# A change to a kernel

A Trainium2 kernel in raw Bass. Each change is traced through the code before it is run; then its result is given, and at the end why.

## The inputs

From the reference program:

~~~python
kernel_name = 'mk_gnn_preln_d2_gnn_r8_4cfd62'
~~~

The reference program's inputs, by name, type and shape:

~~~text
x: float32 [6250, 128]
src: int32 [200000]
dst: int32 [200000]
edge_attr_64: float32 [200000, 64]
edge_weight: float32 [200000]
L0_gnn_We1: float32 [64, 128]
L0_gnn_be1: float32 [128]
L0_gnn_We2: float32 [128, 128]
L0_gnn_be2: float32 [128]
L0_gnn_Wt: float32 [1, 128]
L0_gnn_bt: float32 [128]
L0_gnn_Wn1: float32 [256, 128]
L0_gnn_bn1: float32 [128]
L0_gnn_Wn2: float32 [128, 128]
L0_gnn_bn2: float32 [128]
L1_gnn_W1: float32 [128, 128]
L1_gnn_b1: float32 [128]
L1_gnn_W2: float32 [128, 128]
L1_gnn_b2: float32 [128]
~~~

## The kernel

This version passes the check below. Parts that the changes do not touch are left out, as marked.

~~~python
from contextlib import ExitStack
import concourse.bass as bass
from concourse import mybir
F32 = mybir.dt.float32
F32R = mybir.dt.float32r
BF16 = mybir.dt.bfloat16
F16 = mybir.dt.float16
I32 = mybir.dt.int32
ALU = mybir.AluOpType
ACT = mybir.ActivationFunctionType
AX = mybir.AxisListType
P = 128
D = 128
K_EDGE = 64
N_NODES = 6250
N_EDGES = 200000
EPS = 1e-5
NT = -(-N_NODES // P)
GT = 7
NG = NT // GT
N_PAD = NT * P
assert NG * GT == NT
TB = 4
BLK = TB * P
RING = 4
NPAIR = -(-N_EDGES // (2 * BLK * RING)) * RING
NBODY = NPAIR // RING
NB = 2 * NPAIR
NTILE = NB * TB
E_PAD = NTILE * P
W_LOG2 = 6
W = 1 << W_LOG2
ACC = N_PAD + W
NBP = 98
NBJ = NB // NBP
assert NBP * NBJ == NB
MAX_SWEEPS = N_PAD // W + 1
FULL_TILES = N_EDGES // P
TAIL = N_EDGES % P
assert TAIL in (0, 32, 64, 96)
CW = 10
CK = CW * NT
CB = 4
NCB = 28
NWIN = CB * NCB
C_NODES = NWIN * CW
assert CK <= 512 and NWIN <= P and NCB < NBODY
ROUND = 1.5 * 2.0 ** 23
VISIT = 512
assert VISIT > NB
NP3 = 3
ZK = NP3 * NP3
def gnn_program(nc, x, ea, ew, src, src_tiles, dst_tiles, dst_blocks, We1, be1, We2, be2, Wt, bt, Wn1, bn1, Wn2, bn2,
                W1, b1, W2, b2, out):
    ctx = ExitStack()
    with ctx:
        def sb(name, shape, dt=F32):
            return ctx.enter_context(nc.sbuf_tensor(name, shape, dt))
        def sem(name):
            return ctx.enter_context(nc.semaphore(name))
        def dram(name, shape, dt=F32):
            return nc.dram_tensor(name, shape, dt, kind="Internal").ap()
        table0 = dram("table0", (N_PAD, D))
        table1 = dram("table1", (N_PAD, D))
# ... lines 65 to 68 left out
        xs = sb("xs", [P, NT, D])
        nodes = sb("nodes", [P, NT, D])
# ... lines 71 to 73 left out
        half = sb("half", [P, NT])
        var = sb("var", [P, NT])
        rstd = sb("rstd", [P, NT])
        shift = sb("shift", [P, NT])
# ... lines 78 to 90 left out
        wt_f = sb("wt_f", [ZK, D])
        wt_p = sb("wt_p", [ZK, NP3, D], BF16)
# ... lines 93 to 95 left out
        EC = E_PAD // P
        sizes = [EC, NP3 * EC // 2, RING * BLK, RING * BLK, 2 * BLK]
        arena = sb("arena", [P, sum(sizes)])
        cuts = [sum(sizes[:i]) for i in range(len(sizes) + 1)]
        ew_f, ew_p, ea_s, ew_s, hid = (arena[:, a:b] for a, b in zip(cuts, cuts[1:]))
        ew_p = ew_p.bitcast(BF16).rearrange("p (i c) -> p i c", i=NP3)
# ... lines 102 to 104 left out
        src_t, src_b, key, rel_add = (arena[:, i * NTILE:(i + 1) * NTILE] for i in range(4))
        src_i = rel_add.bitcast(I32)
        c_sums = arena[:, 4 * NTILE:4 * NTILE + NT * CB * CW].rearrange("p (a n) -> p a n", a=NT)
        assert 4 * NTILE + NT * CB * CW <= sum(sizes)
# ... lines 109 to 121 left out
        win_off = sb("win_off", [P, NWIN])
        iota_b = sb("iota_b", [P, P], F16)
        iota_k = sb("iota_k", [P, CK], F16)
        zeros = sb("zeros", [1, CK], BF16)
        hot_src = sb("hot_src", [P, TB, P], BF16)
        hot_key = sb("hot_key", [P, TB, CK], BF16)
        rel = sb("rel", [P, NTILE])
        idx = sb("idx", [P, RING, 2 * TB], I32)
        rows = sb("rows", [P, RING, 2, TB, D])
        tw = sb("tw", [P, 2, BLK])
        ef = sb("ef", [P, 2, BLK])
        msg = sb("msg", [P, 2, TB, D])
        stage, stage2 = (a[:, :, :].rearrange("p q c -> p (q c)")[:, 0:GT * D].rearrange("p (t d) -> p t d", t=GT)
                         for a in (tw, ef))
        dst_b = rows[:, :, :, :, :].rearrange("p u q t d -> p (u q t d)")[0:NBP, 0:NBJ * BLK].bitcast(I32)\
            .rearrange("p (j c) -> p j c", j=NBJ)
        msg_flat = msg[:, :, :, :].rearrange("p q t d -> p (q t d)")
        meets, meets2 = msg_flat[:, 0:NB], msg_flat[:, NB:2 * NB]
        cand_row, span_row = meets[0:1, :], meets2[0:1, :].bitcast(I32)
        hot = sb("hot", [P, 2, TB, W], F32R)
        BANK = 512
        ps = ctx.enter_context(nc.psum_tensor("ps", [P, 8 * BANK], F32))
# ... lines 144 to 147 left out
        p_agg = ps[:, 7 * BANK:7 * BANK + 4 * W].rearrange("p (q s w) -> p q s w", q=2, s=2)
        p_iota = ps[:, 7 * BANK + 4 * W:7 * BANK + 5 * W]
        p_c = [ps[:, q * BANK:q * BANK + CK] for q in (0, 1)]
        p_cs = ps[:, 2 * BANK:2 * BANK + CB * CW]
        p_turn = ps[:, 0:GT * D].rearrange("p (t d) -> p t d", t=GT)
        p_prod = ps[:, 2 * BANK:2 * BANK + GT * D].rearrange("p (t d) -> p t d", t=GT)
        ident = sb("ident", [P, P])
# ... lines 155 to 177 left out
        table1_stored = sem("table1_stored")
        in_loaded = [sem(f"in_loaded{u}") for u in range(RING)]
        idx_loaded = [sem(f"idx_loaded{u}") for u in range(RING)]
        gathered = [[sem(f"gathered{u}{q}") for q in (0, 1)] for u in range(RING)]
        pairs_begun = sem("pairs_begun")
        slot_free = sem("slot_free")
# ... lines 184 to 194 left out
        hot_made = sem("hot_made")
# ... lines 196 to 205 left out
        normed1 = sem("normed1")
        staged1 = sem("staged1")
        turned1 = sem("turned1")
        acc1_made = sem("acc1_made")
        idx1_loaded = [sem(f"idx1_loaded{u}") for u in range(RING)]
        gathered1 = [[sem(f"gathered1{u}{q}") for q in (0, 1)] for u in range(RING)]
        slot1_free = sem("slot1_free")
        hot1_made = sem("hot1_made")
        acc1_added = sem("acc1_added")
# ... lines 215 to 218 left out
        c_hot = sem("c_hot")
        c_hot_free = sem("c_hot_free")
        c_built = sem("c_built")
        c_moved = sem("c_moved")
        c_done = sem("c_done")
        c_added = sem("c_added")
# ... lines 225 to 229 left out
        N_PARAMS = 16
        block = ctx.enter_context(nc.Block())
        def load_params(engine):
            return (engine.value_load(params[0:1, 0:1], min_val=1, max_val=MAX_SWEEPS),
                    engine.value_load(params[0:1, 1:2], min_val=0, max_val=NBODY - NCB - 1),
                    engine.value_load(params[0:1, 2:3], min_val=NCB + 1, max_val=MAX_SWEEPS * NBODY),
                    engine.value_load(params[0:1, 3:4], min_val=NCB + 1, max_val=NBODY))
        def body_at(start, b):
            return nc.s_assert_within(start + b, 0, NBODY - 1,
                                      skip_runtime_bounds_check_because="b ends at NBODY - start")
        def group(ap, g):
            return ap[:, bass.ds(g * GT, GT)]
        def acc_group(g, which=0):
            v = acc[:, which, 0:N_PAD].rearrange("f (p t) -> f t p", t=NT)
            return v[:, bass.ds(g * GT, GT), :]
        @block.sync
        def _(sp):
# ... lines 247 to 291 left out
            with sp.Fori(0, sweeps) as s:
                with sp.Fori(0, NBODY) as b:
                    for u in range(RING):
# ... lines 295 to 300 left out
                        sp.dma_start(ew_s[:, u, :, :], ew_v[:, bass.ds(pair, 1), :, :].rearrange("k a q c -> k (a q) c"))\
                          .then_inc(in_loaded[u], 16)
            sp.wait_ge(acc_added, sweeps * NB)
            sp.dma_start(src_i, src_tiles).then_inc(src_loaded, 16)
            sp.dma_start(count_n[:, :], acc[0:1, 1, 0:N_PAD].rearrange("a (p t) -> a p t", t=NT)).then_inc(counts_moved, 16)
            t1 = table1.rearrange("(p t) d -> p t d", t=NT)
            with sp.Fori(0, NG) as g:
                sp.wait_ge(normed1, g + 1)
                sp.dma_start(t1[:, bass.ds(g * GT, GT), :], nodes[:, bass.ds(g * GT, GT), :]).then_inc(table1_stored, 16)
# ... lines 310 to 326 left out
        def _(pool):
            pool.memset(ident[:, :], 0.0).then_inc(consts_made, 1)
            pool.memset(ones[:, :].bitcast(F32), 1.0).then_inc(consts_made, 1)
            pool.iota(iota_s[:, :], pattern=[[1, W]], base=0, channel_multiplier=0,
                      allow_small_or_imprecise_dtypes=True).then_inc(consts_made, 1)
            for to, pattern, base, step in ((iota_b, [[1, P]], 0, 0), (iota_k, [[1, CK]], 0, 0),
                                            (blk_up, [[1, NB]], 1, 0), (blk_down, [[-1, NB]], NB, 0),
                                            (win_low, [[0, 1]], 0, CW), (win_off, [[CK, NWIN]], 0, 0)):
                pool.iota(to[:, :], pattern=pattern, base=base, channel_multiplier=step,
                          allow_small_or_imprecise_dtypes=True).then_inc(consts_made, 1)
            pool.memset(zeros[:, :], 0.0).then_inc(consts_made, 1)
            pool.wait_ge(consts_made, 10)
            pool.affine_select(out=ident[:, :], in_=ident[:, :], compare_op=ALU.not_equal, fill=1.0,
                               base=0, pattern=[[-1, P]], channel_multiplier=1).then_inc(consts_made, 1)
            pool.wait_ge(sweeps_made, 1)
            sweeps, start, total, bodies = load_params(pool)
            def gathers(table, loaded, free, landed, times):
                with pool.Fori(0, times) as b:
                    for u in range(RING):
                        pool.wait_ge(free, b * RING + u + 1)
                        pool.wait_ge(loaded[u], b * 16 + 16)
                        pool.sem_inc(pairs_begun, 1)
                        for q in (0, 1):
                            for t in range(TB):
                                at = q * TB + t
                                pool.indirect_dma_start(
                                    rows[:, u, q, t, :], None, table,
                                    bass.IndirectOffsetOnAxis(ap=idx[:, u, at:at + 1], axis=0))\
                                    .then_inc(landed[u][q], 16)
            pool.wait_ge(table0_stored, 16 * NG)
            gathers(table0, idx_loaded, slot_free, gathered, sweeps * NBODY)
            pool.wait_ge(table1_stored, 16 * NG)
            gathers(table1, idx1_loaded, slot1_free, gathered1, total)
        @block.scalar
        def _(act):
            def root(which):
                act.wait_ge(var_made, which)
                act.activation(var[:, :], var[:, :], ACT.Sqrt).then_inc(root_made, 1)
# ... lines 365 to 377 left out
            def sigmoid(q, n):
                act.wait_ge(z_done, n)
                act.activation(tw[:, q, :], p_z, ACT.Sigmoid, bias=bt_c).then_inc(tw_made, 1)
            def hidden(q, n):
                act.wait_ge(hid_mm, n)
                act.activation(hid[:, q, :], p_hid[q], ACT.Relu, bias=be1_c).then_inc(hid_made, 1)
            def message(q, n):
                act.wait_ge(pre_made, n)
                m = msg[:, q, :, :].rearrange("p t d -> p (t d)")
                act.activation(m, m, ACT.Relu).then_inc(msg_made, 1)
            def pair_step(b, u, first):
                n = b * (2 * RING) + 2 * u
                if not first:
                    act.wait_ge(ef_made, n)
                sigmoid(0, n + 1)
                hidden(0, n + 1)
                if not first:
                    message(0, n - 1)
                hidden(1, n + 2)
                sigmoid(1, n + 2)
                if not first:
                    message(1, n)
# ... lines 400 to 406 left out
            message(1, sweeps * NB)
            act.wait_ge(acc_added, sweeps * NB)
            with act.Fori(0, NG) as g:
                act.wait_ge(upd_mm, g + 1)
                act.activation(stage, acc_group(g), ACT.Copy).then_inc(acc_staged, 1)
            root(2)
            act.wait_ge(stats_made, 2)
            with act.Fori(0, NG) as g:
                for u in range(GT):
                    t = g * GT + u
                    i = act.activation(nodes[:, bass.ds(t, 1), :].rearrange("p a d -> p (a d)"),
                                       xs[:, bass.ds(t, 1), :].rearrange("p a d -> p (a d)"), ACT.Relu,
                                       bias=shift[:, bass.ds(t, 1)], scale=rstd[:, bass.ds(t, 1)])
                i.then_inc(normed1, 1)
            c_to = c_sums.rearrange("p a (i n) -> p i n a", i=CB)
            with act.Fori(0, NCB) as k:
                act.wait_ge(c_done, k + 1)
                for i in range(CB):
                    act.wait_ge(c_built, k * CB + i + 1)
                    act.activation(c_to[:, i, :, :], p_c[i % 2].rearrange("p (n a) -> p n a", a=NT), ACT.Copy)\
                       .then_inc(c_moved, 1)
            with act.Fori(0, NG) as g:
                act.wait_ge(hid2_mm, g + 1)
                act.wait_ge(out_mm, g + 1)
                act.activation(stage, p_turn, ACT.Relu, bias=b1_c).then_inc(hid2_made, 1)
        @block.tensor
        def _(pe):
# ... lines 434 to 450 left out
            def weight_product(u, q):
                pe.matmul(p_z, wt9[:, :], ew_s[:, u, q, :], start=True, stop=True).then_inc(z_done, 1)
            def hidden_product(u, q):
                k = slice(q * K_EDGE, (q + 1) * K_EDGE)
                pe.matmul(p_hid[q], we1[k, :], ea_s[k, u, :], start=True, stop=True).then_inc(hid_mm, 1)
            def edge_product(q, n):
                pe.wait_ge(hid_made, n)
                pe.matmul(p_ef[q], we2[:, :], hid[:, q, :], start=True, stop=True).then_inc(ef_mm, 1)
            def message_product(q, n):
                pe.wait_ge(ef_made, n)
                for t in range(TB):
                    i = pe.matmul(p_pre[q][:, t * D:(t + 1) * D], ef[:, q, t * P:(t + 1) * P], wn1b[:, :],
                                  start=True, stop=True)
                i.then_inc(pre_mm, 1)
            def aggregate(n):
                pe.wait_ge(msg_made, n)
                pe.wait_ge(hot_made, n)
                for q in (0, 1):
                    for t in range(TB):
                        pe.matmul(p_agg[:, q, 0, :], msg[:, q, t, :], hot_f[:, q, t, :],
                                  start=(t == 0), stop=(t == TB - 1))
                    for t in range(TB):
                        i = pe.matmul(p_agg[:, q, 1, :], ones[:, :], hot[:, q, t, :],
                                      start=(t == 0), stop=(t == TB - 1))
                i.then_inc(agg_mm, 1)
# ... lines 476 to 504 left out
            with pe.Fori(0, NG) as g:
                pe.wait_ge(staged1, g + 1)
                pe.wait_ge(acc1_made, g + 1)
                for u in range(GT):
                    i = pe.transpose(p_turn[:, u, :], stage2[:, u, :], ident[:, :])
                i.then_inc(turned1, 1)
            pe.sem_inc(slot1_free, RING)
            pe.sem_inc(c_done, 1)
            def sum_rows(b, u):
                n = b * (2 * RING) + 2 * u
                pe.wait_ge(hot1_made, n + 2)
                for q in (0, 1):
                    pe.wait_ge(gathered1[u][q], b * (16 * TB) + 16 * TB)
                    for t in range(TB):
                        i = pe.matmul(p_agg[:, q, 0, :], rows[:, u, q, t, :], hot_f[:, q, t, :],
                                      start=(t == 0), stop=(t == TB - 1))
                i.then_inc(slot1_free, 1)
            tiles = pe.alloc_register("tiles")
            pe.reg_mov(tiles, 0)
            def count_window(k, i):
                entry = pe.value_load(win_row[0:1, bass.ds(k + i * NCB, 1)], min_val=0, max_val=VISIT * VISIT - 1)
                visits = nc.s_assert_within(entry // VISIT, 1, NB, skip_runtime_bounds_check_because="the entry's form")
                pe.wait_ge(c_moved, k * CB + i + 1)
                pe.matmul(p_c[i % 2], zeros[:, 0:P], zeros[:, :], start=True, stop=False, skip_group_check=True)
                with pe.Fori(0, visits):
                    used = pe.snap(tiles, min_val=0, max_val=NWIN * NTILE)
                    for t in range(TB):
                        pe.wait_ge(c_hot, used + (t + 1))
                        pe.matmul(p_c[i % 2], hot_src[:, t, :], hot_key[:, t, :], start=False, stop=True,
                                  skip_group_check=True).then_inc(c_hot_free, 1)
                    pe.reg_add(tiles, tiles, TB)
                pe.matmul(p_c[i % 2], zeros[:, 0:P], zeros[:, :], start=False, stop=True, skip_group_check=True)\
                  .then_inc(c_built, 1)
            pe.wait_ge(win_loaded, 16)
            pe.wait_ge(normed1, NG)
            with pe.Fori(0, NCB) as k:
                for i in range(CB):
                    count_window(k, i)
                    sum_rows(k, i)
                pe.wait_ge(c_moved, k * CB + CB + 2)
                pe.wait_ge(c_added, k + 1)
                for a in range(NT):
                    i = pe.matmul(p_cs, nodes[:, a, :], c_sums[:, a, :], start=(a == 0), stop=(a == NT - 1))
                i.then_inc(c_done, 1)
            with pe.Fori(NCB, total) as b:
                for u in range(RING):
                    sum_rows(b, u)
            pe.wait_ge(acc1_added, total * (2 * RING))
            pe.sem_inc(out_mm, 1)
            with pe.Fori(0, NG) as g:
# ... lines 555 to 564 left out
        def _(dve):
            step = [0]
            def chain(instruction):
                step[0] += 1
                return instruction.then_inc(dve_chain, 1)
            def settle():
                dve.wait_ge(dve_chain, step[0])
# ... lines 572 to 574 left out
            chain(dve.tensor_reduce(least[:, :], dst_b, AX.X, ALU.min))
            dve.tensor_reduce(great[:, :], dst_b, AX.X, ALU.max).then_inc(base_made, 2)
            dve.wait_ge(ew_loaded, 16)
            dve.wait_ge(params_loaded, 16 * N_PARAMS)
            for whole, parts in ((ew_f, ew_p), (wt_f[:, :], wt_p[:, :, :])):
                for i in range(NP3):
                    last = dve.tensor_copy(parts[:, i, :], whole)
                    if i < NP3 - 1:
                        chain(last)
                        settle()
                        chain(dve.tensor_tensor(whole, whole, parts[:, i, :], ALU.subtract))
                        settle()
                last.then_inc(ew_split, 1)
            def layer_norm_scales(which):
                m_even, s_even, m_odd, s_odd = (stats[:, :, i] for i in (1, 2, 4, 5))
                chain(dve.tensor_tensor(mean[:, :], m_even, m_odd, ALU.add))
                chain(dve.tensor_tensor(half[:, :], m_even, m_odd, ALU.subtract))
                chain(dve.tensor_tensor(var[:, :], s_even, s_odd, ALU.add))
                settle()
                chain(dve.tensor_scalar(mean[:, :], mean[:, :], 0.5, None, ALU.mult))
                chain(dve.tensor_scalar(half[:, :], half[:, :], 0.5, None, ALU.mult))
                settle()
                chain(dve.tensor_tensor(half[:, :], half[:, :], half[:, :], ALU.mult))
                settle()
                chain(dve.scalar_tensor_tensor(out=var[:, :], in0=var[:, :], scalar=1.0 / D, in1=half[:, :],
                                               op0=ALU.mult, op1=ALU.add))
                settle()
                dve.tensor_scalar(var[:, :], var[:, :], EPS, None, ALU.add).then_inc(var_made, 1)
                dve.wait_ge(root_made, which)
                chain(dve.reciprocal(rstd[:, :], var[:, :]))
                settle()
                dve.scalar_tensor_tensor(out=shift[:, :], in0=mean[:, :], scalar=-1.0, in1=rstd[:, :],
                                         op0=ALU.mult, op1=ALU.mult).then_inc(stats_made, 1)
# ... lines 608 to 673 left out
            def first_windows():
                chain(dve.tensor_copy(base_now[:, :], base_all[0:1, :]))
                chain(dve.tensor_tensor(rel[:, :].rearrange("p (n t) -> p n t", t=TB),
                                        dst_t[:, :].rearrange("p (n t) -> p n t", t=TB),
                                        base_all[:, :].rearrange("p (n a) -> p n a", a=1).to_broadcast([P, NB, TB]),
                                        ALU.subtract))
                settle()
                chain(dve.memset(rel[:, FULL_TILES + (TAIL > 0):NTILE], -float(2 * N_PAD)))
                if TAIL:
                    chain(dve.memset(rel[TAIL:P, FULL_TILES:FULL_TILES + 1], -float(2 * N_PAD)))
                settle()
            def next_windows(done, n):
                dve.tensor_scalar(rel[:, :], rel[:, :], float(W), None, ALU.subtract).then_inc(done, 1)
                dve.tensor_scalar(base_now[:, :], base_now[:, :], W, N_PAD, ALU.add, ALU.min).then_inc(done, 1)
                dve.wait_ge(done, n * 2 + 2)
                dve.sem_inc(windows_moved, 1)
            iota_t = p_iota.rearrange("p (a w) -> p a w", a=1).to_broadcast([P, TB, W])
            def one_hot(b, u, q):
                at = b * (RING * 2 * TB) + (2 * u + q) * TB
                r = rel[:, bass.ds(at, TB)].rearrange("p (t a) -> p t a", a=1).to_broadcast([P, TB, W])
                return dve.tensor_tensor(hot[:, q, :, :], iota_t, r, ALU.is_equal)
            first_windows()
            dve.sem_inc(slot_free, RING)
            def window_base(blk):
                return dve.value_load(base_now[0:1, bass.ds(blk, 1)], min_val=0, max_val=N_PAD)
            def add_sums(total, blk, pairs):
                starts = [window_base(blk + q) for q in (0, 1)]
                dve.wait_ge(agg_mm, pairs)
                for q, at in enumerate(starts):
                    to = acc[:, :, bass.ds(at, W)]
                    dve.wait_ge(acc_added, total + q)
                    dve.tensor_tensor(to, p_agg[:, q, :, :], to, ALU.add).then_inc(acc_added, 1)
            def pair_step(s, b, u, first):
                total = s * NB + b * (2 * RING) + 2 * u
                for q in (0, 1):
                    dve.wait_ge(ef_mm, total + q + 1)
                    dve.wait_ge(tw_made, total + q + 1)
                    dve.scalar_tensor_tensor(out=ef[:, q, :], in0=p_ef[q], scalar=be2_c, in1=tw[:, q, :],
                                             op0=ALU.add, op1=ALU.mult).then_inc(ef_made, 1)
                if not first:
                    add_sums(total - 2, b * (2 * RING) + 2 * u - 2, s * NPAIR + b * RING + u)
                for q in (0, 1):
                    one_hot(b, u, q).then_inc(hot_made, 1)
                for q in (0, 1):
                    dve.wait_ge(pre_mm, total + q + 1)
                    dve.wait_ge(gathered[u][q], (s * NBODY + b) * (16 * TB) + 16 * TB)
                    dve.tensor_tensor(msg[:, q, :, :].rearrange("p t d -> p (t d)"), p_pre[q],
                                      rows[:, u, q, :, :].rearrange("p t d -> p (t d)"), ALU.add)\
# ... lines 722 to 736 left out
            with dve.Fori(0, NG) as g:
# ... lines 738 to 749 left out
                i.then_inc(x1_stats, 1)
            dve.wait_ge(x1_stats, NG)
            layer_norm_scales(2)
            dve.sem_inc(acc1_made, 1)
            with dve.Fori(0, NG) as g:
                dve.wait_ge(normed1, g + 1)
                dve.tensor_copy(stage2, group(nodes, g)).then_inc(staged1, 1)
                dve.wait_ge(turned1, g + 1)
                dve.tensor_copy(acc_group(g), p_turn).then_inc(acc1_made, 1)
            first_windows()
            dve.wait_ge(acc1_made, NG + 1)
            def add_sums1(batches, total, blk, pairs):
                starts = [window_base(blk + q) for q in (0, 1)]
                dve.wait_ge(c_added, batches)
                dve.wait_ge(slot1_free, pairs + RING)
                for q, at in enumerate(starts):
                    to = acc[:, 0, bass.ds(at, W)]
                    dve.wait_ge(acc1_added, total + q)
                    dve.tensor_tensor(to, p_agg[:, q, 0, :], to, ALU.add).then_inc(acc1_added, 1)
            def pair_step1(n, b, u, batches):
                for q in (0, 1):
                    one_hot(b, u, q).then_inc(hot1_made, 1)
                add_sums1(batches, n * (2 * RING) + 2 * u, b * (2 * RING) + 2 * u, n * RING + u + 1)
# ... lines 773 to 792 left out
            tiles = dve.alloc_register("tiles")
            dve.reg_mov(tiles, 0)
            def window_hots(k, i):
                win = k + i * NCB
                entry = dve.value_load(win_row[0:1, bass.ds(win, 1)], min_val=0, max_val=VISIT * VISIT - 1)
                first = entry % VISIT
                visits = nc.s_assert_within(entry // VISIT, 1, NB, skip_runtime_bounds_check_because="the entry's form")
                with dve.Fori(0, visits) as v:
                    blk = nc.s_assert_within(first + v, 0, NB - 1,
                                             skip_runtime_bounds_check_because="the last block is below NB")
                    made = dve.snap(tiles, min_val=0, max_val=NWIN * NTILE)
                    for t in range(TB):
                        at = blk * TB + t
                        dve.wait_ge(c_hot_free, made + (t + 1))
                        dve.tensor_scalar(hot_src[:, t, :], iota_b[:, :], src_b[:, bass.ds(at, 1)], None, ALU.is_equal)
                        dve.tensor_scalar(hot_key[:, t, :], iota_k[:, :], win_off[:, bass.ds(win, 1)],
                                          key[:, bass.ds(at, 1)], ALU.add, ALU.is_equal).then_inc(c_hot, 1)
                    dve.reg_add(tiles, tiles, TB)
            dve.wait_ge(win_loaded, 16)
            dve.sem_inc(c_hot_free, TB)
# ... lines 813 to 815 left out
            with dve.Fori(0, NCB) as k:
                at = body_at(start, k)
                for i in range(CB):
                    window_hots(k, i)
                    pair_step1(k, at, i, k + 1)
                dve.wait_ge(c_done, k + 2)
                dve.wait_ge(acc1_added, k * (2 * RING) + 2 * RING)
                to = acc_c[:, bass.ds(k, 1), :, :].rearrange("p a i n -> p (a i) n")
                dve.tensor_tensor(to, p_cs.rearrange("p (i n) -> p i n", i=CB), to, ALU.add).then_inc(c_added, 1)
            with dve.Fori(NCB, bodies) as b:
                for u in range(RING):
                    pair_step1(b, body_at(start, b), u, NCB + 1)
            with dve.If(sweeps > 1):
                body = dve.alloc_register("body")
                dve.reg_mov(body, bodies)
                with dve.Fori(1, sweeps) as s:
                    done = dve.snap(body, min_val=0, max_val=MAX_SWEEPS * NBODY)
                    dve.wait_ge(acc1_added, done * (2 * RING))
                    next_windows(rel1_made, s - 1)
                    with dve.Fori(0, bodies) as b:
                        done = dve.snap(body, min_val=0, max_val=MAX_SWEEPS * NBODY)
                        for u in range(RING):
                            pair_step1(done, body_at(start, b), u, NCB + 1)
# ... lines 839 to 848 left out
def kernel(x, src, dst, edge_attr_64, edge_weight, **w):
# ... lines 850 to 873 left out
    args = {k: nc.dram_tensor(f"in_{k}", a.shape, mybir.dt.from_np(a.dtype), kind="ExternalInput").ap()
            for k, a in arrays.items()}
    out = nc.dram_tensor("out", (P, NT * D), F32, kind="ExternalOutput").ap()
# ... lines 877 to 880 left out
~~~

## The check

Each version is built for the chip and then run in the instruction-level simulator with its race detector on. The run must end, and the outputs must be finite and agree with the reference within bounds. A version can fail by a data race, a semaphore race, a deadlock, NaN or inf, wrong values, a read of memory that it has not written, or a refusal by the build. The simulator fills memory that was never written with NaN and refuses most reads of bytes that still belong to an earlier tile.

## Change 1, to the kernel above

~~~diff
--- before.py
+++ after.py
@@ -40,6 +40,7 @@
 assert TAIL in (0, 32, 64, 96)
 CW = 10
 CK = CW * NT
+CHB = 2
 CB = 4
 NCB = 28
 NWIN = CB * NCB
@@ -61,7 +62,7 @@
         def dram(name, shape, dt=F32):
             return nc.dram_tensor(name, shape, dt, kind="Internal").ap()
         table0 = dram("table0", (N_PAD, D))
-        table1 = dram("table1", (N_PAD, D))
+        table1 = dram("table1", (N_PAD, NP3 * D), BF16)
         ew_rows = dram("ew_rows", (ZK, E_PAD), BF16)
         base_d = dram("base_d", (NB,), I32)
         great_d = dram("great_d", (NB,), I32)
@@ -94,18 +95,25 @@
         ones = sb("ones", [P, P], F32R)
         iota_s = sb("iota_s", [P, W])
         EC = E_PAD // P
+        CROW = CB * CW
+        HOT = CHB * TB * (P + CK) // 2
         sizes = [EC, NP3 * EC // 2, RING * BLK, RING * BLK, 2 * BLK]
-        arena = sb("arena", [P, sum(sizes)])
+        arena = sb("arena", [P, max(sum(sizes), 2 * NTILE + 2 * NT * CROW + HOT)])
         cuts = [sum(sizes[:i]) for i in range(len(sizes) + 1)]
         ew_f, ew_p, ea_s, ew_s, hid = (arena[:, a:b] for a, b in zip(cuts, cuts[1:]))
         ew_p = ew_p.bitcast(BF16).rearrange("p (i c) -> p i c", i=NP3)
         ea_s = ea_s.rearrange("p (u c) -> p u c", u=RING)
         ew_s = ew_s[0:ZK, :].bitcast(BF16).rearrange("p (u q c) -> p u q c", u=RING, q=2)
         hid = hid.rearrange("p (q c) -> p q c", q=2)
-        src_t, src_b, key, rel_add = (arena[:, i * NTILE:(i + 1) * NTILE] for i in range(4))
+        src_b, key, src_t, rel_add = (arena[:, i * NTILE:(i + 1) * NTILE] for i in range(4))
         src_i = rel_add.bitcast(I32)
-        c_sums = arena[:, 4 * NTILE:4 * NTILE + NT * CB * CW].rearrange("p (a n) -> p a n", a=NT)
-        assert 4 * NTILE + NT * CB * CW <= sum(sizes)
+        at = 2 * NTILE
+        c_sums = [arena[:, at + j * NT * CROW:at + (j + 1) * NT * CROW].rearrange("p (a n) -> p a n", a=NT) for j in (0, 1)]
+        at += 2 * NT * CROW
+        hot_src = arena[:, at:at + CHB * TB * P // 2].bitcast(BF16).rearrange("p (h t c) -> p h t c", h=CHB, t=TB)
+        at += CHB * TB * P // 2
+        hot_key = arena[:, at:at + CHB * TB * CK // 2].bitcast(BF16).rearrange("p (h t c) -> p h t c", h=CHB, t=TB)
+        c_rows = sb("c_rows", [CROW, D])
         dst_t = sb("dst_t", [P, NTILE], I32)
         least = sb("least", [NBP, NBJ], I32)
         great = sb("great", [NBP, NBJ], I32)
@@ -123,22 +131,26 @@
         iota_b = sb("iota_b", [P, P], F16)
         iota_k = sb("iota_k", [P, CK], F16)
         zeros = sb("zeros", [1, CK], BF16)
-        hot_src = sb("hot_src", [P, TB, P], BF16)
-        hot_key = sb("hot_key", [P, TB, CK], BF16)
         rel = sb("rel", [P, NTILE])
         idx = sb("idx", [P, RING, 2 * TB], I32)
-        rows = sb("rows", [P, RING, 2, TB, D])
-        tw = sb("tw", [P, 2, BLK])
+        RROW = RING * 2 * TB * D
+        big = sb("big", [P, RROW * NP3 // 2])
+        assert RROW * NP3 // 2 == RROW + 2 * TB * D + 2 * BLK
+        rows = big[:, 0:RROW].rearrange("p (u q t d) -> p u q t d", u=RING, q=2, t=TB)
+        msg_flat = big[:, RROW:RROW + 2 * TB * D]
+        msg = msg_flat.rearrange("p (q t d) -> p q t d", q=2, t=TB)
+        tw = big[:, RROW + 2 * TB * D:RROW + 2 * TB * D + 2 * BLK].rearrange("p (q c) -> p q c", q=2)
+        rows1 = big[:, :].bitcast(BF16).rearrange("p (u q t i d) -> p u q t i d", u=RING, q=2, t=TB, i=NP3)
+        parts = big[:, 0:2 * GT * D * NP3 // 2].bitcast(BF16).rearrange("p (s t i d) -> p s t i d", s=2, t=GT, i=NP3)
+        left = big[:, GT * D * NP3:GT * D * NP3 + GT * D].rearrange("p (t d) -> p t d", t=GT)
         ef = sb("ef", [P, 2, BLK])
-        msg = sb("msg", [P, 2, TB, D])
-        stage, stage2 = (a[:, :, :].rearrange("p q c -> p (q c)")[:, 0:GT * D].rearrange("p (t d) -> p t d", t=GT)
-                         for a in (tw, ef))
-        dst_b = rows[:, :, :, :, :].rearrange("p u q t d -> p (u q t d)")[0:NBP, 0:NBJ * BLK].bitcast(I32)\
-            .rearrange("p (j c) -> p j c", j=NBJ)
-        msg_flat = msg[:, :, :, :].rearrange("p q t d -> p (q t d)")
+        stage, stage2 = (a.rearrange("p q c -> p (q c)")[:, 0:GT * D].rearrange("p (t d) -> p t d", t=GT)
+                         for a in (tw, ef[:, :, :]))
+        dst_b = big[0:NBP, 0:NBJ * BLK].bitcast(I32).rearrange("p (j c) -> p j c", j=NBJ)
         meets, meets2 = msg_flat[:, 0:NB], msg_flat[:, NB:2 * NB]
         cand_row, span_row = meets[0:1, :], meets2[0:1, :].bitcast(I32)
         hot = sb("hot", [P, 2, TB, W], F32R)
+        hot1 = sb("hot1", [P, 2, TB, W], BF16)
         BANK = 512
         ps = ctx.enter_context(nc.psum_tensor("ps", [P, 8 * BANK], F32))
         p_hid = [ps[:, q * BANK:(q + 1) * BANK] for q in (0, 1)]
@@ -148,7 +160,8 @@
         p_agg = ps[:, 7 * BANK:7 * BANK + 4 * W].rearrange("p (q s w) -> p q s w", q=2, s=2)
         p_iota = ps[:, 7 * BANK + 4 * W:7 * BANK + 5 * W]
         p_c = [ps[:, q * BANK:q * BANK + CK] for q in (0, 1)]
-        p_cs = ps[:, 2 * BANK:2 * BANK + CB * CW]
+        p_cs = ps[0:CROW, 2 * BANK:2 * BANK + D]
+        p_cst = ps[:, 3 * BANK:3 * BANK + CROW]
         p_turn = ps[:, 0:GT * D].rearrange("p (t d) -> p t d", t=GT)
         p_prod = ps[:, 2 * BANK:2 * BANK + GT * D].rearrange("p (t d) -> p t d", t=GT)
         ident = sb("ident", [P, P])
@@ -218,9 +231,15 @@
         src_loaded = sem("src_loaded")
         c_hot = sem("c_hot")
         c_hot_free = sem("c_hot_free")
+        visits_begun = sem("visits_begun")
         c_built = sem("c_built")
         c_moved = sem("c_moved")
         c_done = sem("c_done")
+        c_staged = sem("c_staged")
+        c_turned = sem("c_turned")
+        parts_first = sem("parts_first")
+        parts_chain = sem("parts_chain")
+        parts_made = sem("parts_made")
         c_added = sem("c_added")
         hid2_mm = sem("hid2_mm")
         hid2_made = sem("hid2_made")
@@ -304,9 +323,11 @@
             sp.dma_start(src_i, src_tiles).then_inc(src_loaded, 16)
             sp.dma_start(count_n[:, :], acc[0:1, 1, 0:N_PAD].rearrange("a (p t) -> a p t", t=NT)).then_inc(counts_moved, 16)
             t1 = table1.rearrange("(p t) d -> p t d", t=NT)
-            with sp.Fori(0, NG) as g:
-                sp.wait_ge(normed1, g + 1)
-                sp.dma_start(t1[:, bass.ds(g * GT, GT), :], nodes[:, bass.ds(g * GT, GT), :]).then_inc(table1_stored, 16)
+            sp.sem_inc(table1_stored, 2 * 16)
+            for g in range(NG):
+                sp.wait_ge(parts_made, g + 1)
+                sp.dma_start(t1[:, g * GT:(g + 1) * GT, :], parts[:, g % 2].rearrange("p t i d -> p t (i d)"))\
+                  .then_inc(table1_stored, 16)
             body = sp.alloc_register("body")
             sp.reg_mov(body, 0)
             with sp.Fori(0, sweeps) as s:
@@ -340,7 +361,7 @@
                                base=0, pattern=[[-1, P]], channel_multiplier=1).then_inc(consts_made, 1)
             pool.wait_ge(sweeps_made, 1)
             sweeps, start, total, bodies = load_params(pool)
-            def gathers(table, loaded, free, landed, times):
+            def gathers(table, to, loaded, free, landed, times):
                 with pool.Fori(0, times) as b:
                     for u in range(RING):
                         pool.wait_ge(free, b * RING + u + 1)
@@ -350,13 +371,18 @@
                             for t in range(TB):
                                 at = q * TB + t
                                 pool.indirect_dma_start(
-                                    rows[:, u, q, t, :], None, table,
+                                    to(u, q, t), None, table,
                                     bass.IndirectOffsetOnAxis(ap=idx[:, u, at:at + 1], axis=0))\
                                     .then_inc(landed[u][q], 16)
             pool.wait_ge(table0_stored, 16 * NG)
-            gathers(table0, idx_loaded, slot_free, gathered, sweeps * NBODY)
-            pool.wait_ge(table1_stored, 16 * NG)
-            gathers(table1, idx1_loaded, slot1_free, gathered1, total)
+            gathers(table0, lambda u, q, t: rows[:, u, q, t, :], idx_loaded, slot_free, gathered, sweeps * NBODY)
+            for g in range(NG):
+                pool.wait_ge(normed1, g + 1)
+                if g:
+                    pool.wait_ge(turned1, g)
+                pool.tensor_copy(stage2, nodes[:, g * GT:(g + 1) * GT, :]).then_inc(staged1, 1)
+            pool.wait_ge(table1_stored, 16 * (NG + 2))
+            gathers(table1, lambda u, q, t: rows1[:, u, q, t].rearrange("p i d -> p (i d)"), idx1_loaded, slot1_free, gathered1, total)
         @block.scalar
         def _(act):
             def root(which):
@@ -411,20 +437,37 @@
                 act.activation(stage, acc_group(g), ACT.Copy).then_inc(acc_staged, 1)
             root(2)
             act.wait_ge(stats_made, 2)
-            with act.Fori(0, NG) as g:
+            for g in range(NG):
                 for u in range(GT):
                     t = g * GT + u
-                    i = act.activation(nodes[:, bass.ds(t, 1), :].rearrange("p a d -> p (a d)"),
-                                       xs[:, bass.ds(t, 1), :].rearrange("p a d -> p (a d)"), ACT.Relu,
-                                       bias=shift[:, bass.ds(t, 1)], scale=rstd[:, bass.ds(t, 1)])
+                    i = act.activation(nodes[:, t, :],
+                                       xs[:, t, :], ACT.Relu,
+                                       bias=shift[:, t:t + 1], scale=rstd[:, t:t + 1])
                 i.then_inc(normed1, 1)
-            c_to = c_sums.rearrange("p a (i n) -> p i n a", i=CB)
-            with act.Fori(0, NCB) as k:
-                act.wait_ge(c_done, k + 1)
-                for i in range(CB):
+                act.wait_ge(normed1, g + 1)
+                act.wait_ge(table1_stored, 16 * (g + 1))
+                act.activation(parts[:, g % 2, :, 0, :], nodes[:, g * GT:(g + 1) * GT, :], ACT.Copy).then_inc(parts_first, 1)
+            def move_windows(k, half, windows):
+                for i in windows:
                     act.wait_ge(c_built, k * CB + i + 1)
-                    act.activation(c_to[:, i, :, :], p_c[i % 2].rearrange("p (n a) -> p n a", a=NT), ACT.Copy)\
-                       .then_inc(c_moved, 1)
+                    act.activation(c_sums[half].rearrange("p a (i n) -> p i n a", i=CB)[:, i, :, :],
+                                   p_c[i % 2].rearrange("p (n a) -> p n a", a=NT), ACT.Copy).then_inc(c_moved, 1)
+            def move_rows(batches):
+                act.wait_ge(c_done, batches + 1)
+                act.activation(c_rows[:, :], p_cs, ACT.Copy).then_inc(c_staged, 1)
+            move_windows(0, 0, range(CB))
+            with act.Fori(0, (NCB - 2) // 2) as kk:
+                for j in (0, 1):
+                    k = kk * 2 + (1 + j)
+                    act.wait_ge(c_done, k)
+                    move_windows(k, (1 + j) % 2, range(CB - 1))
+                    move_rows(k)
+                    move_windows(k, (1 + j) % 2, [CB - 1])
+            act.wait_ge(c_done, NCB - 1)
+            move_windows(NCB - 1, (NCB - 1) % 2, range(CB - 1))
+            move_rows(NCB - 1)
+            move_windows(NCB - 1, (NCB - 1) % 2, [CB - 1])
+            move_rows(NCB)
             with act.Fori(0, NG) as g:
                 act.wait_ge(hid2_mm, g + 1)
                 act.wait_ge(out_mm, g + 1)
@@ -510,42 +553,68 @@
                 i.then_inc(turned1, 1)
             pe.sem_inc(slot1_free, RING)
             pe.sem_inc(c_done, 1)
+            pe.sem_inc(c_staged, 1)
             def sum_rows(b, u):
                 n = b * (2 * RING) + 2 * u
                 pe.wait_ge(hot1_made, n + 2)
                 for q in (0, 1):
                     pe.wait_ge(gathered1[u][q], b * (16 * TB) + 16 * TB)
                     for t in range(TB):
-                        i = pe.matmul(p_agg[:, q, 0, :], rows[:, u, q, t, :], hot_f[:, q, t, :],
-                                      start=(t == 0), stop=(t == TB - 1))
+                        for p in range(NP3):
+                            i = pe.matmul(p_agg[:, q, 0, :], rows1[:, u, q, t, p, :], hot1[:, q, t, :],
+                                          start=(t == 0 and p == 0), stop=(t == TB - 1 and p == NP3 - 1))
                 i.then_inc(slot1_free, 1)
-            tiles = pe.alloc_register("tiles")
-            pe.reg_mov(tiles, 0)
+            seen = pe.alloc_register("seen")
+            pe.reg_mov(seen, 0)
             def count_window(k, i):
                 entry = pe.value_load(win_row[0:1, bass.ds(k + i * NCB, 1)], min_val=0, max_val=VISIT * VISIT - 1)
                 visits = nc.s_assert_within(entry // VISIT, 1, NB, skip_runtime_bounds_check_because="the entry's form")
                 pe.wait_ge(c_moved, k * CB + i + 1)
                 pe.matmul(p_c[i % 2], zeros[:, 0:P], zeros[:, :], start=True, stop=False, skip_group_check=True)
                 with pe.Fori(0, visits):
-                    used = pe.snap(tiles, min_val=0, max_val=NWIN * NTILE)
+                    used = pe.snap(seen, min_val=0, max_val=NWIN * NB)
+                    pe.wait_ge(c_hot, used + 1)
+                    pe.sem_inc(visits_begun, 1)
+                    h = used % CHB
                     for t in range(TB):
-                        pe.wait_ge(c_hot, used + (t + 1))
-                        pe.matmul(p_c[i % 2], hot_src[:, t, :], hot_key[:, t, :], start=False, stop=True,
-                                  skip_group_check=True).then_inc(c_hot_free, 1)
-                    pe.reg_add(tiles, tiles, TB)
+                        m = pe.matmul(p_c[i % 2], hot_src[:, bass.ds(h, 1), t, :].rearrange("p a c -> p (a c)"),
+                                      hot_key[:, bass.ds(h, 1), t, :].rearrange("p a c -> p (a c)"),
+                                      start=False, stop=True, skip_group_check=True)
+                    m.then_inc(c_hot_free, 1)
+                    pe.reg_add(seen, seen, 1)
                 pe.matmul(p_c[i % 2], zeros[:, 0:P], zeros[:, :], start=False, stop=True, skip_group_check=True)\
                   .then_inc(c_built, 1)
+            cuts = [NT * i // (CB - 1) for i in range(CB)]
+            def row_sums(batches, half, i):
+                if i == 0:
+                    pe.wait_ge(c_moved, batches * CB + 2)
+                    pe.wait_ge(c_staged, batches)
+                for a in range(cuts[i], cuts[i + 1]):
+                    m = pe.matmul(p_cs, c_sums[half][:, a, :], nodes[:, a, :], start=(a == 0), stop=(a == NT - 1))
+                if i == CB - 2:
+                    m.then_inc(c_done, 1)
+            def turn_rows(batches):
+                pe.wait_ge(c_staged, batches + 1)
+                pe.wait_ge(c_added, batches)
+                pe.transpose(p_cst, c_rows[:, :], ident[0:CROW, 0:CROW]).then_inc(c_turned, 1)
             pe.wait_ge(win_loaded, 16)
             pe.wait_ge(normed1, NG)
-            with pe.Fori(0, NCB) as k:
+            def batch(k, half, first):
                 for i in range(CB):
+                    sum_rows(k, i)
+                    if i == CB - 1 and not first:
+                        turn_rows(k)
                     count_window(k, i)
-                    sum_rows(k, i)
-                pe.wait_ge(c_moved, k * CB + CB + 2)
-                pe.wait_ge(c_added, k + 1)
-                for a in range(NT):
-                    i = pe.matmul(p_cs, nodes[:, a, :], c_sums[:, a, :], start=(a == 0), stop=(a == NT - 1))
-                i.then_inc(c_done, 1)
+                    if i < CB - 1 and not first:
+                        row_sums(k, 1 - half, i)
+            batch(0, 0, True)
+            with pe.Fori(0, (NCB - 2) // 2) as kk:
+                for j in (0, 1):
+                    batch(kk * 2 + (1 + j), (1 + j) % 2, False)
+            batch(NCB - 1, (NCB - 1) % 2, False)
+            for i in range(CB - 1):
+                row_sums(NCB, (NCB - 1) % 2, i)
+            turn_rows(NCB)
             with pe.Fori(NCB, total) as b:
                 for u in range(RING):
                     sum_rows(b, u)
@@ -576,13 +645,13 @@
             dve.tensor_reduce(great[:, :], dst_b, AX.X, ALU.max).then_inc(base_made, 2)
             dve.wait_ge(ew_loaded, 16)
             dve.wait_ge(params_loaded, 16 * N_PARAMS)
-            for whole, parts in ((ew_f, ew_p), (wt_f[:, :], wt_p[:, :, :])):
+            for whole, pieces in ((ew_f, ew_p), (wt_f[:, :], wt_p[:, :, :])):
                 for i in range(NP3):
-                    last = dve.tensor_copy(parts[:, i, :], whole)
+                    last = dve.tensor_copy(pieces[:, i, :], whole)
                     if i < NP3 - 1:
                         chain(last)
                         settle()
-                        chain(dve.tensor_tensor(whole, whole, parts[:, i, :], ALU.subtract))
+                        chain(dve.tensor_tensor(whole, whole, pieces[:, i, :], ALU.subtract))
                         settle()
                 last.then_inc(ew_split, 1)
             def layer_norm_scales(which):
@@ -688,10 +757,10 @@
                 dve.wait_ge(done, n * 2 + 2)
                 dve.sem_inc(windows_moved, 1)
             iota_t = p_iota.rearrange("p (a w) -> p a w", a=1).to_broadcast([P, TB, W])
-            def one_hot(b, u, q):
+            def one_hot(to, b, u, q):
                 at = b * (RING * 2 * TB) + (2 * u + q) * TB
                 r = rel[:, bass.ds(at, TB)].rearrange("p (t a) -> p t a", a=1).to_broadcast([P, TB, W])
-                return dve.tensor_tensor(hot[:, q, :, :], iota_t, r, ALU.is_equal)
+                return dve.tensor_tensor(to[:, q, :, :], iota_t, r, ALU.is_equal)
             first_windows()
             dve.sem_inc(slot_free, RING)
             def window_base(blk):
@@ -713,7 +782,7 @@
                 if not first:
                     add_sums(total - 2, b * (2 * RING) + 2 * u - 2, s * NPAIR + b * RING + u)
                 for q in (0, 1):
-                    one_hot(b, u, q).then_inc(hot_made, 1)
+                    one_hot(hot, b, u, q).then_inc(hot_made, 1)
                 for q in (0, 1):
                     dve.wait_ge(pre_mm, total + q + 1)
                     dve.wait_ge(gathered[u][q], (s * NBODY + b) * (16 * TB) + 16 * TB)
@@ -751,9 +820,17 @@
             dve.wait_ge(x1_stats, NG)
             layer_norm_scales(2)
             dve.sem_inc(acc1_made, 1)
-            with dve.Fori(0, NG) as g:
-                dve.wait_ge(normed1, g + 1)
-                dve.tensor_copy(stage2, group(nodes, g)).then_inc(staged1, 1)
+            for g in range(NG):
+                dve.wait_ge(parts_first, g + 1)
+                if g:
+                    dve.wait_ge(parts_made, g)
+                dve.tensor_tensor(left, nodes[:, g * GT:(g + 1) * GT, :], parts[:, g % 2, :, 0, :], ALU.subtract)\
+                   .then_inc(parts_chain, 1)
+                dve.wait_ge(parts_chain, 2 * g + 1)
+                dve.tensor_copy(parts[:, g % 2, :, 1, :], left).then_inc(parts_chain, 1)
+                dve.wait_ge(parts_chain, 2 * g + 2)
+                dve.tensor_tensor(parts[:, g % 2, :, 2, :], left, parts[:, g % 2, :, 1, :], ALU.subtract)\
+                   .then_inc(parts_made, 1)
                 dve.wait_ge(turned1, g + 1)
                 dve.tensor_copy(acc_group(g), p_turn).then_inc(acc1_made, 1)
             first_windows()
@@ -766,9 +843,10 @@
                     to = acc[:, 0, bass.ds(at, W)]
                     dve.wait_ge(acc1_added, total + q)
                     dve.tensor_tensor(to, p_agg[:, q, 0, :], to, ALU.add).then_inc(acc1_added, 1)
-            def pair_step1(n, b, u, batches):
+            def pair_hots(b, u):
                 for q in (0, 1):
-                    one_hot(b, u, q).then_inc(hot1_made, 1)
+                    one_hot(hot1, b, u, q).then_inc(hot1_made, 1)
+            def pair_sums(n, b, u, batches):
                 add_sums1(batches, n * (2 * RING) + 2 * u, b * (2 * RING) + 2 * u, n * RING + u + 1)
             dve.wait_ge(src_loaded, 16)
             chain(dve.tensor_scalar(src_b, src_i, 1.0 / NT, 0.5 / NT - 0.5, ALU.mult, ALU.add))
@@ -790,8 +868,8 @@
             if TAIL:
                 chain(dve.memset(key[TAIL:P, FULL_TILES:FULL_TILES + 1], -1.0))
             settle()
-            tiles = dve.alloc_register("tiles")
-            dve.reg_mov(tiles, 0)
+            seen = dve.alloc_register("seen")
+            dve.reg_mov(seen, 0)
             def window_hots(k, i):
                 win = k + i * NCB
                 entry = dve.value_load(win_row[0:1, bass.ds(win, 1)], min_val=0, max_val=VISIT * VISIT - 1)
@@ -800,31 +878,45 @@
                 with dve.Fori(0, visits) as v:
                     blk = nc.s_assert_within(first + v, 0, NB - 1,
                                              skip_runtime_bounds_check_because="the last block is below NB")
-                    made = dve.snap(tiles, min_val=0, max_val=NWIN * NTILE)
+                    made = dve.snap(seen, min_val=0, max_val=NWIN * NB)
+                    dve.wait_ge(c_hot_free, made + 1)
+                    h = made % CHB
                     for t in range(TB):
                         at = blk * TB + t
-                        dve.wait_ge(c_hot_free, made + (t + 1))
-                        dve.tensor_scalar(hot_src[:, t, :], iota_b[:, :], src_b[:, bass.ds(at, 1)], None, ALU.is_equal)
-                        dve.tensor_scalar(hot_key[:, t, :], iota_k[:, :], win_off[:, bass.ds(win, 1)],
-                                          key[:, bass.ds(at, 1)], ALU.add, ALU.is_equal).then_inc(c_hot, 1)
-                    dve.reg_add(tiles, tiles, TB)
+                        dve.tensor_scalar(hot_src[:, bass.ds(h, 1), t, :].rearrange("p a c -> p (a c)"), iota_b[:, :],
+                                          src_b[:, bass.ds(at, 1)], None, ALU.is_equal)
+                        m = dve.tensor_scalar(hot_key[:, bass.ds(h, 1), t, :].rearrange("p a c -> p (a c)"), iota_k[:, :],
+                                              win_off[:, bass.ds(win, 1)], key[:, bass.ds(at, 1)],
+                                              ALU.add, ALU.is_equal)
+                    m.then_inc(c_hot, 1)
+                    dve.reg_add(seen, seen, 1)
             dve.wait_ge(win_loaded, 16)
-            dve.sem_inc(c_hot_free, TB)
+            dve.sem_inc(c_hot_free, CHB)
             dve.sem_inc(c_moved, 2)
             dve.sem_inc(c_added, 1)
             acc_c = acc[:, 0, 0:C_NODES].rearrange("p (i k n) -> p k i n", k=NCB, n=CW)
-            with dve.Fori(0, NCB) as k:
+            def add_rows(batches):
+                dve.wait_ge(c_turned, batches)
+                to = acc_c[:, bass.ds(batches - 1, 1), :, :].rearrange("p a i n -> p (a i) n")
+                dve.tensor_tensor(to, p_cst.rearrange("p (i n) -> p i n", i=CB), to, ALU.add).then_inc(c_added, 1)
+            def batch(k, first):
                 at = body_at(start, k)
                 for i in range(CB):
+                    pair_hots(at, i)
                     window_hots(k, i)
-                    pair_step1(k, at, i, k + 1)
-                dve.wait_ge(c_done, k + 2)
-                dve.wait_ge(acc1_added, k * (2 * RING) + 2 * RING)
-                to = acc_c[:, bass.ds(k, 1), :, :].rearrange("p a i n -> p (a i) n")
-                dve.tensor_tensor(to, p_cs.rearrange("p (i n) -> p i n", i=CB), to, ALU.add).then_inc(c_added, 1)
+                    pair_sums(k, at, i, 1 if first else k)
+                if not first:
+                    dve.wait_ge(acc1_added, k * (2 * RING) + 2 * RING)
+                    add_rows(k)
+            batch(0, True)
+            with dve.Fori(1, NCB) as k:
+                batch(k, False)
+            dve.wait_ge(acc1_added, NCB * (2 * RING))
+            add_rows(NCB)
             with dve.Fori(NCB, bodies) as b:
                 for u in range(RING):
-                    pair_step1(b, body_at(start, b), u, NCB + 1)
+                    pair_hots(body_at(start, b), u)
+                    pair_sums(b, body_at(start, b), u, NCB + 1)
             with dve.If(sweeps > 1):
                 body = dve.alloc_register("body")
                 dve.reg_mov(body, bodies)
@@ -835,7 +927,8 @@
                     with dve.Fori(0, bodies) as b:
                         done = dve.snap(body, min_val=0, max_val=MAX_SWEEPS * NBODY)
                         for u in range(RING):
-                            pair_step1(done, body_at(start, b), u, NCB + 1)
+                            pair_hots(body_at(start, b), u)
+                            pair_sums(done, body_at(start, b), u, NCB + 1)
                         dve.reg_add(body, body, 1)
             dve.sem_inc(hid2_made, 1)
             dve.sem_inc(out_made, 1)
~~~

### Trace

1. The diff, in order.
- Constant `CHB = 2`. `table1` becomes [N_PAD, 384] BF16.
- Arena: size, order of `src_b, key, src_t, rel_add`, two `c_sums`, `hot_src`/`hot_key` moved in with CHB halves, new `c_rows`.
- `big` holds rows, msg and tw, with views `rows1`, `parts`, `left`. New `hot1` in BF16.
- PSUM: `p_cs` is [40,128] in bank 2, `p_cst` [128,40] in bank 3.
- Semaphores: `visits_begun`, `c_staged`, `c_turned`, `parts_first`, `parts_chain`, `parts_made`.
- SP: `table1_stored` raised by 32, then NG stores from `parts[:, g % 2]`.
- Pool: copies nodes to `stage2`; gathers into `rows1`.
- ACT: makes part 0; moves windows and rows.
- PE: `sum_rows` over three parts, visit-wise `count_window`, split `row_sums`, `turn_rows`.
- DVE: parts 1 and 2, `pair_hots`/`pair_sums`, visit-wise hots, `add_rows`.

2. Sizes. NT = 49, NG = 7, NPAIR = 196, NBODY = 49, NB = 392, NTILE = 1568. The old arena sum is 1568+2352+2048+2048+1024 = 9040 words. The new layout is 3136 + 3920 + 512 + 1960 = 9528, so the arena grows 1952 bytes. `c_rows` adds 512 and `hot1` 1024, while 4944 bytes of hot buffers leave. The total shrinks.

3. `big`: RROW = 4096, and 6144 = 4096 + 1024 + 1024, so the assert holds. `rows1` needs 4·2·4·3·128 = 12288 BF16, exactly 6144 words. `parts` takes words 0..2688 and `left` 2688..3584, disjoint. Can a gather overwrite `parts` or `left` early? Pool waits `table1_stored` at 16·9 = 144, i.e. 32 plus all seven full stores, and each store follows DVE's `parts_made`. That is a full count, and it closes. Whether `meets` (in the msg area) is used in lines 773 to 792 cannot be fully seen; no judgement rests on it.

4. Arena overlap. `src_t` and `rel_add` occupy 3136..6272, inside `c_sums` (3136..7056). ACT writes `c_sums` only after `c_built`, which needs `c_hot` from DVE, issued after the `settle()` that ends the key work. The hot halves at 7056..9528 cover old `ew_s` and `hid`, whose PE reads precede the last `agg_mm` that DVE awaited. Nothing is exposed.

5. Hot halves. `c_hot_free` starts at 2. Visit 0 waits for 1, visit 1 for 2, visit 2 for 3 (visit 0 freed), visit m for m+1, which implies visit m-2 is consumed. PE waits `used + 1`. The last matmul of a visit carries the increment, and the Trainium skill's TensorE page states that MATMULs complete in program order, so all four tiles are covered.

6. Batch pipeline, k = 1. PE: `count_window(1,0)` waits `c_moved` 5; `row_sums(1,0,0)` waits `c_moved` 6 (2 + windows 0..3) and `c_staged` 1 (initial). `c_done` goes to 2 at i = 2. ACT's `move_rows(1)` waits 2 and sets `c_staged` 2. `turn_rows(1)` waits `c_staged` 2 and `c_added` 1. DVE `add_rows(1)` waits `c_turned` 1. For k = 14: ACT waits `c_done` 14, meaning row sum 13 is done, the last reader of half 0. Last: `move_rows(28)` waits 29, which the trailing `row_sums` produces; `add_rows(28)` waits 28. `c_added` ends at 29 = NCB + 1. No cycle: `pair_hots` precedes `window_hots`, matching PE's `sum_rows` before `count_window`.

7. Could bank 7 collide, with DVE reading `p_iota` while PE writes `p_agg`? PE waits `hot1_made` at n+2, after both one-hots; the next pair's hots follow `pair_sums`, which waited `slot1_free`. The windows between them read SBUF only. Banks 0, 1, 2 and 3 are handed over by `c_built`/`c_moved`, `c_done`/`c_staged` and `c_turned`/`c_added`.

8. Operands. `rows1` and `hot1` are both BF16. `p_cs` gets stationary [128,40] and moving [128,128], both F32, giving [40,128]. The transpose uses a 40×40 identity and F32 output. Three BF16 parts carry about 24 bits, so values should hold. Pool's copy touches only SBUF; its `stage2` reuse waits `turned1` at g.

9. Now the `parts` ring of two slots. SP runs
`sp.wait_ge(parts_made, g + 1)` then `sp.dma_start(t1[...], parts[:, g % 2]...).then_inc(table1_stored, 16)`,
and ACT runs `act.wait_ge(table1_stored, 16 * (g + 1))` before writing `parts[:, g % 2, :, 0, :]`. The start value is 32. g = 0 waits 16 and g = 1 waits 32, both met by `sem_inc` alone. g = 2 waits 48, meant as "store 0 finished". g = 6 waits 112, meant as stores 0..4 finished.

10. Can store 1 contribute to that 48? Store 1 is issued once `parts_made` is 2. DVE reaches 2 after `parts_first` 2 (ACT's g = 1 work), its own chain and `turned1` 1. None of these waits on store 0. SP has no wait on `table1_stored` between issues. So stores 0 and 1 may both be in flight while ACT stands at the wait for 48.

11. Does same-queue issue order rescue it? The Trainium skill's DMA page says completion is not FIFO per issuing engine, that each DMA's 16 is a sum of increments from separate engines, and that two in-flight DMAs sharing one semaphore let a wait pass on the later one's increments. Thus 48 can be reached with, say, 10 from store 0 and 6 from store 1. ACT would then overwrite slot 0 while store 0 still reads it. The old code waited on this semaphore only at its full total, so the intermediate wait is new. Elsewhere, the rings use one semaphore per slot (`in_loaded[u]`, `gathered[u][q]`).

12. Is another edge ordering store 0 before ACT's g = 2 write? ACT has only `normed1` on itself and this wait; DVE's `parts_chain` and `parts_made` do not involve the store's completion; Pool awaits only the final total. None is found.

13. Weighing. Sizes, banks, halves and the batch pipeline close. The open place is ACT's intermediate wait on `table1_stored`, first at g = 2, which different stores' increments can meet. The consequent overwrite of `parts` is a data race, but the wait itself is the root and is met first. The forecast is a semaphore race; the remaining doubt is whether the detector treats stores of one queue as ordered.

Verdict before the run: it fails with a semaphore race (chance of passing: 25 in 100).

### Result

The version failed with a semaphore race.

~~~text
SemaphoreRace: SP (I-257) increments semaphore 129:table1_stored from 48 to 64 and is not ordered after Activation (I-1028)'s wait for it >= 48, which can be met by SP (I-255) (incremented it to 48) and also by this update: on hardware the wait may pass after either.
~~~

## Trying a fix

Steps 10 to 12 found this fault. In the message, SP's I-255 is store 0 (`table1_stored` 32 to 48), I-257 is store 1 (48 to 64), and Activation's I-1028 is its g = 2 wait for 48. A repair must order each store behind the earlier store's full count.

~~~diff
--- before.py
+++ after.py
@@ -327,4 +327,5 @@
             for g in range(NG):
                 sp.wait_ge(parts_made, g + 1)
+                sp.wait_ge(table1_stored, 16 * (g + 2))
                 sp.dma_start(t1[:, g * GT:(g + 1) * GT, :], parts[:, g % 2].rearrange("p t i d -> p t (i d)"))\
                   .then_inc(table1_stored, 16)
~~~

Store g now starts at 32 + 16g, so every increment is ordered after those that ACT's wait counts. At g = 0 the initial 32 suffices, and store 0 supplies the 48 that store 1 needs, so no deadlock arises. Both `parts` slots remain, and Pool's total of 144 is unchanged. The remaining risk is a fault hidden later, in the batch pipeline or in left-out uses of the memory now under `rows1`. Chance of passing: 80 in 100.

The patched version passed the check.

The run confirms that ordering the stores removes the race and leaves no second fault that the check finds; the patched version was not run on a chip. It cures the fault with more order than needed: stores of different slots no longer overlap. "A repair must order each store behind the earlier store's full count" is too strong: by the rule, one semaphore per slot would also do, with ACT's and Pool's waits changed to match, because each later store to a slot is issued only after ACT's wait for that slot. The printed lines show no other such place.

## Why change 1 failed

The deciding rule is in the Trainium skill's DMA page: two DMAs in flight on one semaphore can fill each other's count, because up to 16 engines finish independently. By that page a chip can be harmed too: ACT may overwrite slot 0 while store 0 still reads it, putting wrong rows in `table1`.

The earlier kernel stored `nodes` directly, with no slot reuse, and awaited only the full total of 112.

The trace in hindsight. The forecast was right, and steps 9 to 12 decided it. The doubt in step 13, whether the detector orders stores of one queue, is settled for this wait: it does not order their increments of `table1_stored`, and nothing is ordered across the engines over which a store may be spread.

Step 3 left the use of `meets` open and step 4 rested partly on left-out PE and DVE lines; the passing run showed no fault there. The overwrite of `parts` named in step 13 is the same fault's consequence, and the patched version does not have it.

To carry over. Wherever several DMAs raise one semaphore, as in a ring whose slots are freed by DMA completions, check every wait below the semaphore's full total: if the next DMA on that semaphore can be issued before the DMAs that the wait counts have finished, its increments can meet the wait, even from the same queue.
